# Rescheduling the head and tail of the attention phase: halved Wv split, reordered early stores, spread FFN and first-unit loads, tail row sums on VectorE

A Trainium2 kernel in raw Bass, reviewed for correctness before it was run.

## The reference

~~~python
import numpy as np
import jax
import jax.numpy as jnp
def _softmax(x, axis=-1):
    return jax.nn.softmax(x, axis=axis)
def _gelu(x):
    return jax.nn.gelu(x, approximate=True)
def _silu(x):
    return jax.nn.silu(x)
def _sigmoid(x):
    return jax.nn.sigmoid(x)
def _layernorm(x, axis=-1, eps=1e-05):
    m = jnp.mean(x, axis=axis, keepdims=True)
    v = jnp.var(x, axis=axis, keepdims=True)
    return (x - m) / jnp.sqrt(v + eps)
def _scatter_add(tgt, idx, src, axis=0):
    return tgt.at[idx].add(src)
def _segment_sum(src, seg, n):
    return jax.ops.segment_sum(src, seg, n)
kernel_name = 'mk_seq_postln_d1_jaxref_r4_6f3937'
def setup_inputs(seed: int=0):
    np.random.seed(seed)
    _w = jnp.asarray
    def _L0_attn_setup():
        import jax, jax.numpy as jnp
        import numpy as np
        D_MODEL = 256
        N_HEADS = 16
        D_HIDDEN = 1024
        BATCH = 2
        N_CTX = 512
        def _split_heads(t, n_heads):
            B, S, D = t.shape
            return t.reshape(B, S, n_heads, D // n_heads).transpose(0, 2, 1, 3)
        key = jax.random.key(seed)
        ks = jax.random.split(key, 4)
        scale = 0.02
        x = jax.random.normal(ks[0], (BATCH, N_CTX, D_MODEL), dtype=jnp.float32)
        Wk = jax.random.normal(ks[1], (D_MODEL, D_MODEL), dtype=jnp.float32) * scale
        bk = jnp.zeros((D_MODEL,), dtype=jnp.float32)
        Wv = jax.random.normal(ks[2], (D_MODEL, D_HIDDEN), dtype=jnp.float32) * scale
        bv = jnp.zeros((D_HIDDEN,), dtype=jnp.float32)
        Wf = jax.random.normal(ks[3], (D_HIDDEN, D_MODEL), dtype=jnp.float32) * scale
        bf = jnp.zeros((D_MODEL,), dtype=jnp.float32)
        return {'x': x, 'Wk': Wk, 'bk': bk, 'Wv': Wv, 'bv': bv, 'Wf': Wf, 'bf': bf}
    _L0_attn_in = _L0_attn_setup()
    def _L0_ffn_setup():
        import jax, jax.numpy as jnp
        import numpy as np
        DIM = 256
        HIDDEN = 768
        SCALE = 1.0 / 127.0
        def _dequant(w_int, dtype):
            return w_int.astype(dtype) * jnp.asarray(SCALE, dtype)
        key = jax.random.key(seed)
        k_x, k_g, k_u, k_d = jax.random.split(key, 4)
        x = jax.random.normal(k_x, (4, 512, DIM), dtype=jnp.float32)
        w_gate = jax.random.randint(k_g, (HIDDEN, DIM), -127, 128, dtype=jnp.int32)
        w_up = jax.random.randint(k_u, (HIDDEN, DIM), -127, 128, dtype=jnp.int32)
        w_down = jax.random.randint(k_d, (DIM, HIDDEN), -127, 128, dtype=jnp.int32)
        return {'x': x, 'w_gate': w_gate, 'w_up': w_up, 'w_down': w_down}
    _L0_ffn_in = _L0_ffn_setup()
    _d = {'L0_attn_x': _L0_attn_in['x'], 'L0_attn_Wk': _L0_attn_in['Wk'], 'L0_attn_bk': _L0_attn_in['bk'], 'L0_attn_Wv': _L0_attn_in['Wv'], 'L0_attn_bv': _L0_attn_in['bv'], 'L0_attn_Wf': _L0_attn_in['Wf'], 'L0_attn_bf': _L0_attn_in['bf'], 'L0_ffn_w_gate': _L0_ffn_in['w_gate'], 'L0_ffn_w_up': _L0_ffn_in['w_up'], 'L0_ffn_w_down': _L0_ffn_in['w_down']}
    _x0 = _d['L0_attn_x']
    _d['L0_attn_x'] = jax.random.normal(jax.random.fold_in(jax.random.key(seed), 1), (8, 1024, 256), dtype=_x0.dtype)
    del _x0
    return _d
def reference(L0_attn_x, L0_attn_Wk, L0_attn_bk, L0_attn_Wv, L0_attn_bv, L0_attn_Wf, L0_attn_bf, L0_ffn_w_gate, L0_ffn_w_up, L0_ffn_w_down):
    def _L0_attn_ref(x, Wk, bk, Wv, bv, Wf, bf):
        import jax, jax.numpy as jnp
        import numpy as np
        D_MODEL = 256
        N_HEADS = 16
        D_HIDDEN = 1024
        BATCH = 2
        N_CTX = 512
        def _split_heads(t, n_heads):
            B, S, D = t.shape
            return t.reshape(B, S, n_heads, D // n_heads).transpose(0, 2, 1, 3)
        B, S, D = x.shape
        H = N_HEADS
        Q = _split_heads(x, H)
        K = _split_heads(x @ Wk + bk, H)
        V = _split_heads(x @ Wv + bv, H)
        causal = jnp.tril(jnp.ones((S, S), dtype=bool))
        mask = jnp.where(causal, 0.0, -jnp.inf).astype(x.dtype)
        scores = jnp.einsum('bhqd,bhkd->bhqk', Q, K) + mask
        attn = jax.nn.softmax(scores, axis=-1)
        o = jnp.einsum('bhqk,bhkd->bhqd', attn, V)
        o = o.transpose(0, 2, 1, 3).reshape(B, S, -1)
        return x + jax.nn.gelu(o, approximate=False) @ Wf + bf
    def _L0_ffn_ref(x, w_gate, w_up, w_down):
        import jax, jax.numpy as jnp
        import numpy as np
        DIM = 256
        HIDDEN = 768
        SCALE = 1.0 / 127.0
        def _dequant(w_int, dtype):
            return w_int.astype(dtype) * jnp.asarray(SCALE, dtype)
        wg = _dequant(w_gate, x.dtype)
        wu = _dequant(w_up, x.dtype)
        wd = _dequant(w_down, x.dtype)
        gate = jnp.einsum('bsd,hd->bsh', x, wg)
        up = jnp.einsum('bsd,hd->bsh', x, wu)
        h = jax.nn.silu(gate) * up
        return jnp.einsum('bsh,dh->bsd', h, wd)
    x = L0_attn_x
    x = _layernorm(x + _L0_attn_ref(x, L0_attn_Wk, L0_attn_bk, L0_attn_Wv, L0_attn_bv, L0_attn_Wf, L0_attn_bf), axis=-1)
    x = _layernorm(x + _L0_ffn_ref(x, L0_ffn_w_gate, L0_ffn_w_up, L0_ffn_w_down), axis=-1)
    return x
_drawn_inputs = setup_inputs
def setup_inputs(seed=0):
    import zlib
    import numpy as np
    out = dict(_drawn_inputs(seed))
    spreads = {'L0_attn_bk': (0.0, 0.8), 'L0_attn_bv': (0.0, 0.372), 'L0_attn_bf': (0.0, 0.1)}
    factors = {'L0_attn_Wk': 5.078, 'L0_attn_Wv': 4.415}
    for name, (base, spread) in spreads.items():
        noise = np.random.default_rng([zlib.crc32(name.encode()), seed]).standard_normal(out[name].shape)
        drawn = base * np.exp(spread * noise) if base else spread * noise
        out[name] = jnp.asarray(drawn.astype(out[name].dtype))
    for name, factor in factors.items():
        out[name] = (out[name] * factor).astype(out[name].dtype)
    return out
~~~

## The kernel before

This version passed the check below.

Parts that the change does not touch are left out, as marked.

~~~python
from contextlib import ExitStack
import concourse.bass as bass
from concourse import mybir
F32 = mybir.dt.float32
F32R = mybir.dt.float32r
BF16 = mybir.dt.bfloat16
F16 = mybir.dt.float16
I32 = mybir.dt.int32
ALU = mybir.AluOpType
ACT = mybir.ActivationFunctionType
AX = mybir.AxisListType
P = 128
BANK = 512
MASKED = -1.0e30
EPS = 1.0e-5
HSCALE = 0.125
SQ = 32
LN_EXP = "natural_log_exp_and_others"
QSCALE = 1.0 / 127.0
HSTEP = 64
SROWS = 48
SHROWS = 2
GT = tuple((0, u) for u in range(4)) + tuple((1, u) for u in range(8))
T_USES = ((0,), (3, 1), (2, 10), (4,), (5,), (6,), (7,), (8,), (11, 9))
S_USES = (((0, 0), (2, 0)), ((4, 0),), ((5, 0),), ((1, 0), (5, 1)), ((6, 0),), ((7, 0),), ((3, 0),), ((4, 1), (6, 1)), ((7, 1),))
S_ORDER = tuple(g for use in S_USES for g in use)
NU = 9
NS = 12
NBURST = 6
RINGP = 3
LEAD = 2
PV_ORDER = (0, 1, 2, 3, 4, 5, 6, 10, 7, 8, 9, 11)
PV_AT = (2, 2, 3, 3, 4, 4, 5, 5, 6, 7, 7, 7)
O0_AT = 4
O1_AT = 8
DEN_AT = 9
DEN_COPY_AT = 10
ALONE = 2
JOB_AT = (4, 5, 6)
EARLY_AT = (0, 1, 2, 3, 7, 8, 9, 10)
EARLY_BANK = (0, 1, 0, 1, 1, 0, 1, 0)
EARLY_WAIT = (-1, 0, 1, 2, 4, 4, 5, 6)
YSCALE = 2048.0
# ... lines 44 to 55 left out
def build(nc, xT, x, Wk, bk, Wv, bv, Wf, bf, wg, wu, wd, out):
    B, D, S = xT.shape
    HV = Wv.shape[1]
    FH = wg.shape[1]
    DH = 16
    H = D // DH
    DV = HV // H
    DC = D // P
    HC = HV // P
    FC = FH // P
    NT = S // P
    PAIRS = B * H // 2
    U = BANK
    UT = U // P
    UNITS = B * S // U
    HPC = P // DH
    assert DH * 8 == P and DV * 2 == P and S == 2 * U and 3 * DH == SROWS and UT == 4
    qd = nc.dram_tensor("q_rows", (3, B, H, DH, S), F32, kind="Internal").ap()
    kd = nc.dram_tensor("k_rows", (3, B, H, DH, S), F32, kind="Internal").ap()
    vd = nc.dram_tensor("v_pairs", (PAIRS, NT, P, P), F32, kind="Internal").ap()
    od = nc.dram_tensor("o_heads", (B, HV, S), F32, kind="Internal").ap()
    sd = nc.dram_tensor("shifts", (PAIRS, 2, SHROWS, S), F32, kind="Internal").ap()
    dd = nc.dram_tensor("denominators", (PAIRS, 2, 2, BANK), F32, kind="Internal").ap()
    rd = nc.dram_tensor("reciprocals", (B, H, S), F32, kind="Internal").ap()
    with ExitStack() as ctx:
        def sb(name, shape, dt, c=ctx):
            return c.enter_context(nc.sbuf_tensor(name, shape, dt))
        def sem(name):
            return ctx.enter_context(nc.semaphore(name))
# ... lines 85 to 115 left out
        RING = 4
        qctx = ExitStack()
        Q = [sb(f"q_stack{i}", [HSTEP + SROWS + SHROWS, S], F32R, qctx) for i in range(RING)]
        qctx.close()
        dn = [dn0, sb("den_wide1", [P, HC, U], F32)]
        K = [sb(f"k_stack{i}", [HSTEP + SROWS + SHROWS, S], F32R) for i in range(RING)]
        V = [sb(f"v_pair{i}", [P, NT, P], F32) for i in range(RING)]
# ... lines 123 to 138 left out
        def q0_of(t):
            c, u = GT[t]
            return max(BANK * c, P * u)
        def width_of(t):
            return BANK * (GT[t][0] + 1) - q0_of(t)
        W = [sb(f"weights{i}", [P, 2, BANK], F32, abctx) for i in range(NU)]
        def use_of(t):
            return next(i for i, use in enumerate(T_USES) if t in use)
        def place_of(t):
            use = T_USES[use_of(t)]
            start = sum(width_of(i) for i in use[:use.index(t)])
            return slice(start, start + width_of(t))
        def weights(t):
            return W[use_of(t)][:, :, place_of(t)]
        acc0 = [sb(f"weight_sum0{i}", [P, 2, BANK], F32, abctx) for i in range(2)]
# ... lines 154 to 174 left out
        rg = [ctx.enter_context(nc.psum_tensor(f"ring{i}", [P, 2, BANK], F32)) for i in range(RINGP)]
        oo = [ctx.enter_context(nc.psum_tensor(f"o_acc{i}", [P, BANK], F32)) for i in range(2)]
# ... lines 177 to 258 left out
        JOBS = [("k", c, 0) for c in range(DC)] + [("v", i, hf) for i in range(UT) for hf in range(2)]
        NVB = len(v_banks)
        NJ = len(JOBS)
        NV = NJ - DC
        SHARE = (range(0, 3), range(3, 5), range(5, 8), range(8, 10))
        GROUPS = PAIRS // 4
# ... lines 265 to 289 left out
        MASKED_USES = tuple(i for i, use in enumerate(T_USES) if is_diag(use[0]))
        NM = len(MASKED_USES)
        def masked(t):
            return MASKED_USES.index(use_of(t)) + 1
        def max_count(j):
# ... lines 295 to 297 left out
        ADDS = (1, 2, 3, 10, 7, 8, 9, 11)
        NA = len(ADDS)
        def added(t):
            return ADDS.index(t) + 1
        STEPS_B = PAIRS + 5
        LOOP_B = (STEPS_B, 12, 4, UNITS - ALONE - 4)
        STEPS_C = UNITS + 1
        LOOP_C = (STEPS_C, 3, 2, (UNITS - 6) // 2)
# ... lines 306 to 308 left out
        def _(sp):
# ... lines 310 to 317 left out
            def store_early(a, c):
                hi, lo = ((x_hi, x_lo), (xe_hi, xe_lo))[a]
                sp.wait_ge(s_xes, a + 1)
                store_half(qd, (hi, hi, lo), s_qst if c else s_row0, a, c)
            def store_early_k(a, c):
                hi, lo = ((k_hi, k_lo), (ke_hi, ke_lo))[a]
                sp.wait_ge(s_eks, DC * a + c + 1)
                store_half(kd, (hi, lo, hi), s_kst if c else s_row0, a, c)
            def store_early_v(a, i):
                sp.wait_ge(s_eev, NV * a + 2 * (i + 1))
                put_v(a, i)
# ... lines 329 to 420 left out
            def attend(r, it):
# ... lines 422 to 433 left out
                if 1 <= r <= PAIRS:
                    move_shifts(n - 1)
                    load_shifts(r - 1, n - 1)
                if r == 0:
                    for i in range(2):
                        store_early_v(1, i)
                if r == 1:
                    for i in range(2, UT):
                        store_early_v(1, i)
                    load_v(0, 0)
                    load_v(1, 0)
                if a is not None:
                    if k == 1:
                        store_k(a)
                    if k == 2:
                        store_v(a, 0)
                        if r // 4 + ALONE + 1 < UNITS:
                            load_x(a + 1)
                    if k == 3:
                        store_v(a, 1)
                if r % 4 == 3 and 7 <= r < 4 * GROUPS + 7:
                    load_den((r - 7) // 4 + it)
                if 3 <= r < PAIRS + 3:
                    store_o(r - 3, n - 3)
                    store_den(r - 3, n - 3)
# ... lines 459 to 462 left out
                if r == 4:
                    sp.dma_start(wf_sb[:], Wf.rearrange("(c p) n -> p c n", p=P)).then_inc(s_w_in, 16)
                if r == PAIRS - 6:
                    sp.wait_ge(s_job, NJ * (UNITS - ALONE))
                    sp.wait_ge(s_xs, UNITS - ALONE)
                    sp.wait_ge(s_qst, 16 * 3 * UNITS)
                    sp.wait_ge(s_kst, 16 * 3 * UNITS)
                    for stored in s_vst:
                        sp.wait_ge(stored, 16 * UNITS)
                    for i in range(2):
                        sp.wait_ge(s_ost[i], 16 * (PAIRS // B // 2))
                    sp.wait_ge(s_rst, 16 * 2)
                    load_rest()
                    load_g(0, 0)
                if r == PAIRS - 4:
                    load_dn(0, 0)
                if r == PAIRS + 1:
                    sp.wait_ge(s_wrest, 3)
                    load_g(1, 0)
            def load_g(r, it):
                b, t0 = unit_of(r, it)
                n = r + 2 * it
                if r >= 2:
                    sp.wait_ge(s_wf, UT * (n - 1))
                    settle(sp, s_passed["sp"])
                    sp.wait_ge(s_y, UT * (n - 1))
                    settle(sp, s_passed["sp"])
                sp.dma_start(g[r % 2][:], od[bass.ds(b, 1), :, t0:t0 + U].rearrange(
                    "o (c p) t -> (o p) c t", p=P)).then_inc(s_g[r % 2], 16)
                sp.dma_start(xn[r % 2][:], x[bass.ds(n * U, U), :].rearrange(
                    "(i p) d -> p i d", p=P)).then_inc(s_xn[r % 2], 16)
            def load_dn(r, it):
                b, t0 = unit_of(r, it)
                n = r + 2 * it
                if r >= 2:
                    sp.wait_ge(s_gn, HC * (n - 1))
                    settle(sp, s_passed["sp"])
                for h in range(2):
                    sp.dma_start(dn[r % 2][DV * h:DV * (h + 1)], rd[bass.ds(b, 1), h:H:2, t0:t0 + U].rearrange(
                        "o c t -> (o c) t").partition_broadcast(DV)).then_inc(s_dn[r % 2], 16)
            def load_rest():
                sp.dma_start(wi_in[0][:].rearrange("p (c n) -> p c n", c=DC),
                             wg.rearrange("(c p) n -> p c n", p=P)).then_inc(s_w_in, 16)
                sp.dma_start(wi_in[1][:].rearrange("p (c n) -> p c n", c=DC),
                             wu.rearrange("(c p) n -> p c n", p=P)).then_inc(s_w_in, 16)
                sp.dma_start(wi_in[2][:].rearrange("p (c n) -> p c n", c=FC),
                             wd.rearrange("(c p) n -> p c n", p=P)).then_inc(s_w_in, 16)
            load_early_x(0)
            sp.dma_start(wk_in[:], Wk.rearrange("(c p) n -> p c n", p=P)).then_inc(s_wk_in, 16)
            load_early_x(1)
            sp.dma_start(wv_in[:], Wv.rearrange("(c p) n -> p c n", p=P)).then_inc(s_wv_in, 16)
            sp.dma_start(bk_sb[:], bk).then_inc(s_bk, 16)
            sp.dma_start(bv_sb[:], bv).then_inc(s_w_in, 16)
            sp.dma_start(bf_sb[:], bf.partition_broadcast(P)).then_inc(s_w_in, 16)
            store_early(0, 0)
            store_early(0, 1)
            store_early(1, 0)
            store_early_k(0, 0)
            store_early_k(1, 0)
            store_early(1, 1)
            sp.wait_ge(s_krows, 2 * RING)
            load_stacks(0, 0)
            for a in range(ALONE):
                store_early_k(a, 1)
            load_x(ALONE, True)
            for i in range(UT):
                store_early_v(0, i)
            walk(sp, *LOOP_B, attend)
            for i in range(2):
                sp.wait_ge(s_ost[i], 16 * PAIRS // 2)
            for i in range(2):
                sp.wait_ge(s_dst[i], 16 * PAIRS // 2)
            def finish(r, it):
                n = r + 2 * it
                if r + 2 < UNITS:
                    load_dn(r + 2, it)
                if r + 2 < UNITS:
                    load_g(r + 2, it)
                if r == 0:
# ... lines 542 to 550 left out
            for i in range(2):
                sp.wait_ge(s_out[i], 16 * UNITS // 2)
        @block.gpsimd
        def _(pool):
            pool.memset(ident32[:], 0.0).then_inc(s_blank, 1)
            pool.memset(causal[:], 0.0).then_inc(s_blank, 1)
            pool.wait_ge(s_blank, 2)
            pool.affine_select(out=ident32[:], in_=ident32[:], compare_op=ALU.not_equal, fill=1.0, base=0,
                               pattern=[[-1, P]], channel_multiplier=1).then_inc(s_const, 1)
            last = causal[:, BANK - P:BANK]
            pool.affine_select(out=last, in_=last, compare_op=ALU.is_ge, fill=MASKED, base=0,
                               pattern=[[-1, P]], channel_multiplier=1).then_inc(s_const, 1)
            pool.wait_ge(s_wvhi, 1)
            pool.tensor_tensor(wv_lo[:], wv_in[:], wv_hi[:].bitcast(F32), ALU.subtract).then_inc(s_wvs, 1)
            pool.wait_ge(s_const, 4)
            pool.wait_ge(s_wvs, 1)
            for i in range(RING):
                for h in range(2):
                    if i + h:
                        pool.wait_ge(s_krows, 2 * i + h)
                    low = HSTEP * h + SQ
                    pool.memset(K[i][low:HSTEP * h + SROWS + SHROWS, :].bitcast(F32), -1.0).then_inc(s_krows, 1)
            def mask(i, rt, n):
                pool.wait_ge(s_w, NU * n + i + 1)
                settle(pool, s_passed["pool"])
                if i == 0:
                    if rt >= 2:
                        pool.wait_ge(s_den, n - 1)
                        settle(pool, s_passed["pool"])
                    pool.affine_select(out=acc0[rt % 2][:, :, 0:P], in_=W[0][:, :, 0:P], compare_op=ALU.is_ge, fill=0.0,
                                       base=0, pattern=[[0, 2], [1, P]], channel_multiplier=-1)
                if len(T_USES[i]) == 1:
                    diag = W[i][:, :, 0:P]
                    pattern = [[0, 2], [1, P]]
                else:
                    step = place_of(T_USES[i][1]).start
                    diag = W[i][:, :, 0:2 * step].rearrange("p h (b q) -> p h b q", q=step)[:, :, :, 0:P]
                    pattern = [[0, 2], [0, 2], [1, P]]
                pool.affine_select(out=diag, in_=diag, compare_op=ALU.is_ge, fill=0.0, base=0,
                                   pattern=pattern, channel_multiplier=-1).then_inc(s_sel, 1)
            def split_shifts(r, n):
                pool.wait_ge(s_max, NS * (n + 1))
# ... lines 593 to 599 left out
                pool.tensor_tensor(shift_parts[:, :, 1], rowmax[r % 2][:], shift_parts[:, :, 0].bitcast(F32),
                                   ALU.subtract).then_inc(s_shp, 1)
            def x_low(a):
                pool.wait_ge(s_xhi, a + 1 - ALONE)
                settle(pool, s_passed["pool"])
                pool.tensor_tensor(x_lo[:], xt[:], x_hi[:].bitcast(F32), ALU.subtract).then_inc(s_xs, 1)
            def add(t, rt, n):
                c, u = GT[t]
                w = width_of(t)
                acc = (acc0 if c == 0 else acc1)[rt % 2]
                dst = acc[:, :, BANK - w:BANK]
                if is_diag(t):
                    pool.wait_ge(s_sel, NM * n + masked(t))
                else:
                    pool.wait_ge(s_w, NU * n + use_of(t) + 1)
                if t == 10:
                    pool.wait_ge(s_add1, 2 * (n + 1))
                elif t != 1:
                    pool.wait_ge(s_add, NA * n + added(t) - 1)
                other = W[0][:, :, BANK - w:BANK] if t == 1 else dst
                pool.tensor_tensor(dst, other, weights(t), ALU.add).then_inc(s_add, 1)
            def attend(r, it):
                n = r + RING * it
                if 1 <= r <= PAIRS:
                    split_shifts(r - 1, n - 1)
                now, m = LEAD <= r < PAIRS + LEAD, (r - LEAD, n - LEAD)
                if now:
                    mask(0, *m)
                    mask(1, *m)
                if LEAD < r <= PAIRS + LEAD:
                    add(11, r - LEAD - 1, n - LEAD - 1)
                if now:
                    mask(2, *m)
                    add(1, *m)
                    add(2, *m)
                    add(3, *m)
                if r % 4 == 0 and unit_beside(r, it) is not None:
                    x_low(unit_beside(r, it))
                if now:
                    add(10, *m)
                    add(7, *m)
                    mask(7, *m)
                    add(8, *m)
                    mask(8, *m)
                    add(9, *m)
            walk(pool, *LOOP_B, attend)
            def finish(r, it):
                if r >= 1:
                    m = r - 1 + 2 * it
                    for f in range(FC):
                        pool.wait_ge(s_hh, FC * m + f + 1)
                        pool.tensor_tensor(h_lo[:, f], h32[f % 2][:], h_hi[:, f],
                                           ALU.subtract).then_inc(s_hl, 1)
            walk(pool, *LOOP_C, finish)
        @block.tensor
        def _(pe):
            def mm(o, l, r, start, stop):
                return nc.tensor.matmul(o, l, r, start=start, stop=stop)
            def job(j, bank, x_hi, x_lo, ready):
                what, i, hf = JOBS[j]
                last = 3 * DC - 1
                for c in range(DC):
                    if what == "k":
                        cols = slice(P * i, P * (i + 1))
                        terms = ((wk_hi[:, c, cols], x_hi[:, c]), (wk_hi[:, c, cols], x_lo[:, c]),
                                 (wk_lo[:, c, cols], x_hi[:, c]))
                    else:
                        toks, cols = slice(P * i, P * (i + 1)), slice(BANK * hf, BANK * (hf + 1))
                        terms = ((x_hi[:, c, toks], wv_hi[:, c, cols]), (x_hi[:, c, toks], wv_lo[:, c, cols]),
                                 (x_lo[:, c, toks], wv_hi[:, c, cols]))
                    for k, (l, m) in enumerate(terms):
                        e = mm(bank, l, m, 3 * c + k == 0, 3 * c + k == last)
                e.then_inc(ready, 1)
            pe.wait_ge(s_wks, 1)
            for a in range(ALONE):
                pe.wait_ge(s_xes, a + 1)
                for j in range(DC):
                    job(j, k_banks[DC * a + j], *((x_hi, x_lo), (xe_hi, xe_lo))[a], s_ej)
            pe.wait_ge(s_wvs, 1)
            for v in range(NV):
                if v >= NVB:
                    pe.wait_ge(s_eev, v - NVB + 1)
                job(DC + v, v_banks[v % NVB], x_hi, x_lo, s_ej)
            pe.wait_ge(s_eks, DC * ALONE)
            pe.wait_ge(s_eev, NV - 2)
            pe.wait_ge(s_const, 4)
            pe.wait_ge(s_krows, 2 * RING)
            def job_beside(r, it, b):
                found = job_at(r, it, b)
                if found is None:
                    return
                i, a = found
                if i == 0:
                    pe.wait_ge(s_xs, a + 1 - ALONE)
                    if r >= 4:
                        wait_job_copied(pe, a - 1, NJ - 1)
                    else:
                        pe.wait_ge(s_eev, NV + 3)
                else:
                    wait_job_copied(pe, a, i - 1)
                    if NBURST * r + b == EARLY_AT[-1] + 1:
                        pe.wait_ge(s_eev, 2 * NV)
                if b in JOB_AT[:2] and r >= LEAD:
                    pe.wait_ge(s_oev, 2 * (r - LEAD + RING * it) + 1)
                job(i, oo[0][:], x_hi, x_lo, s_job)
            def score(j, r, n, it):
# ... lines 706 to 708 left out
                if r >= LEAD and NU * (r - LEAD) + j > 0:
                    pe.wait_ge(s_w, NU * (n - LEAD) + j)
                elif j >= 2:
                    pe.wait_ge(s_max, NS * n + max_count(j - 2))
# ... lines 713 to 722 left out
                e.then_inc(s_sc, 1)
            def scoreT(i, rt, n, it):
                q, k = Q[rt % RING], K[rt % RING]
                if i == 0:
                    pe.wait_ge(s_shl[rt % RING], 16 * 2 * (rt // RING + it + 1))
                if rt + LEAD < PAIRS and i >= 2:
                    pe.wait_ge(s_max, NS * (n + LEAD) + max_count(i - 2))
                elif rt + LEAD <= PAIRS and i < 2:
                    pe.wait_ge(s_max, NS * (n + LEAD - 1) + max_count(NU + i - 2))
                else:
                    pe.wait_ge(s_w, NU * n + i - 2)
# ... lines 734 to 740 left out
            def weigh(t, r, rp, n, it):
# ... lines 742 to 752 left out
                if is_diag(t):
                    pe.wait_ge(s_sel, NM * n + masked(t))
                for h in range(2):
                    e = mm(oo[c][DV * h:DV * (h + 1), BANK - width_of(t):BANK],
                           V[rp % RING][:, u, DV * h:DV * (h + 1)], weights(t)[:, h], u == 0, u == 4 * c + 3)
                e.then_inc(s_pv, 1)
            def denominators(rn, n):
                pe.wait_ge(s_oev, 2 * (n + 1))
                pe.wait_ge(s_add, NA * (n + 1))
                for h in range(2):
                    for c in range(2):
# ... lines 764 to 817 left out
            def gate_up(r, m):
# ... lines 819 to 822 left out
                for f in range(FC):
                    if r > 0 or f >= 2:
                        pe.wait_ge(s_h, FC * m + f - 1)
                    cols = slice(P * f, P * (f + 1))
                    for ps, w in ((gate_ps[f % 2], wg_sb), (up_ps[f % 2], wu_sb)):
# ... lines 828 to 831 left out
            def down(m):
                for i in range(UT):
                    for f in range(FC):
                        if i == 0:
                            pe.wait_ge(s_hl, FC * m + f + 1)
                        for k, part_ in enumerate((h_hi, h_lo)):
                            e = mm(dn_ps[:, D * i:D * (i + 1)], part_[:, f, P * i:P * (i + 1)], wd_sb[:, f],
# ... lines 839 to 858 left out
        def _(act):
            def copy(o, i):
                return nc.scalar.activation(o, i, ACT.Copy)
            act.preload_act_table_set(LN_EXP)
            def copy_v(j, a, bank):
                what, i, hf = JOBS[j]
                act.wait_ge(s_job, NJ * (a - ALONE) + j + 1)
                if hf == 0:
                    act.wait_ge(s_vst[i], 16 * a)
                copy(vs[:, i, BANK * hf:BANK * (hf + 1)], bank).then_inc(s_ev, 1)
            def x_high(a, first):
                act.wait_ge(s_xt, 16 * (a + 1 - ALONE))
                if first:
                    act.wait_ge(s_ej, DC * ALONE + NV)
                else:
                    act.wait_ge(s_job, NJ * (a - ALONE))
                if first:
                    act.wait_ge(s_row0, 16 * 6 * ALONE)
                act.wait_ge(s_qst, 16 * 3 * a)
                copy(x_hi[:], xt[:]).then_inc(s_xhi, 1)
            def k_high(c, a, bank):
                act.wait_ge(s_job, NJ * (a - ALONE) + c + 1)
                act.wait_ge(s_kst, 16 * 3 * a)
                nc.scalar.activation(k_hi[:, c], bank, ACT.Identity, bias=bk_sb[:, c:c + 1]).then_inc(s_khi, 1)
            def copy_early_v(a, v, bank):
                what, i, hf = JOBS[DC + v]
                act.wait_ge(s_ej, DC * ALONE + NV * a + v + 1)
                if a and hf == 0:
                    act.wait_ge(s_vst[i], 16 * a)
                copy(vs[:, i, BANK * hf:BANK * (hf + 1)], bank).then_inc(s_eev, 1)
            act.wait_ge(s_wv_in, 16)
            copy(wv_hi[:], wv_in[:]).then_inc(s_wvhi, 1)
            for v in range(NV):
                copy_early_v(0, v, v_banks[v % NVB])
            act.wait_ge(s_wks, 1)
            act.wait_ge(s_wvs, 1)
            act.wait_ge(s_const, 4)
            def exponent(i, rt, n):
                act.wait_ge(s_st, NU * n + i + 1)
                if rt >= 1:
                    act.wait_ge(s_pv, NS * (n - 1) + max(PV_ORDER.index(t) for t in T_USES[i]) + 1)
                    if i in (3, 4, 5):
                        act.wait_ge(s_add1, 2 * (n - 1) + (1 if i < 5 else 2))
                    else:
                        act.wait_ge(s_add, NA * (n - 1) + max(added(max(t, 1)) for t in T_USES[i]))
                nc.scalar.activation(W[i][:], bank_of("t", i)[:], ACT.Exp).then_inc(s_w, 1)
            def copy_o(c, ro, n, it):
                act.wait_ge(s_pv, NS * n + (NS if c else 4))
                if c == 0 and ro >= 2:
                    act.wait_ge(s_ost[ro % 2], 16 * (ro // 2 + (RING // 2) * it))
                copy(osb[ro % 2][:, BANK * c:BANK * (c + 1)], oo[c][:]).then_inc(s_oev, 1)
            def copy_den(rn, n, it):
                act.wait_ge(s_den, n + 1)
                if rn >= 2:
                    act.wait_ge(s_dst[rn % 2], 16 * (rn // 2 + (RING // 2) * it))
                copy(den_sb[rn % 2][:], oo[1][:]).then_inc(s_dev, 1)
            def gelus(r, n, slices=range(HC)):
                for c in slices:
# ... lines 917 to 952 left out
            def finish(r, it):
                n = r + 2 * it
                if r >= 1:
# ... lines 956 to 960 left out
                    for f in range(FC + 1):
                        if f < FC:
                            act.wait_ge(s_gu, FC * m + f + 1)
                            nc.scalar.activation(sg[f % 2][:], gate_ps[f % 2], ACT.Silu,
                                                 scale=QSCALE / YSCALE).then_inc(s_si, 1)
                        if f > 0:
                            if f == 1 and r >= 2:
                                act.wait_ge(s_dn_ps, UT * m)
                            act.wait_ge(s_h, FC * m + f)
                            copy(h_hi[:, f - 1], h32[(f - 1) % 2][:]).then_inc(s_hh, 1)
                if r + 1 < UNITS:
                    gelus(r + 1, n + 1)
# ... lines 973 to 980 left out
        def _(dve):
# ... lines 982 to 984 left out
            def split_wk():
                dve.wait_ge(s_wk_in, 16)
                v.tensor_copy(wk_hi[:], wk_in[:]).then_inc(s_w_hi, 1)
                dve.wait_ge(s_w_hi, 1)
                v.tensor_tensor(wk_lo[:], wk_in[:], wk_hi[:].bitcast(F32), ALU.subtract).then_inc(s_wks, 1)
            def split_early_x(a):
                landed, hi, lo = ((xt, x_hi, x_lo), (xt_e, xe_hi, xe_lo))[a]
                dve.wait_ge(s_xe[a], 16)
                v.tensor_copy(hi[:], landed[:]).then_inc(s_xeh, 1)
                dve.wait_ge(s_xeh, a + 1)
                v.tensor_tensor(lo[:], landed[:], hi[:].bitcast(F32), ALU.subtract).then_inc(s_xes, 1)
            def split_early_k(a, c):
                hi, lo = ((k_hi, k_lo), (ke_hi, ke_lo))[a]
                bank = k_banks[DC * a + c]
                dve.wait_ge(s_ej, DC * a + c + 1)
                v.tensor_scalar(hi[:, c], bank, bk_sb[:, c:c + 1], None, ALU.add).then_inc(s_ekh, 1)
                dve.wait_ge(s_ekh, DC * a + c + 1)
                v.scalar_tensor_tensor(lo[:, c], bank, bk_sb[:, c:c + 1], hi[:, c].bitcast(F32),
                                       ALU.add, ALU.subtract).then_inc(s_eks, 1)
            def ffn_weights():
                dve.wait_ge(s_w_in, 16 * 6)
                for dst, src in ((wg_sb, wi_in[0]), (wu_sb, wi_in[1]), (wd_sb, wi_in[2])):
                    v.tensor_copy(dst[:].rearrange("p c n -> p (c n)"), src[:]).then_inc(s_wrest, 1)
            def k_part2(a, c, bank):
                dve.wait_ge(s_khi, DC * (a - ALONE) + c + 1)
                v.scalar_tensor_tensor(k_lo[:, c], bank, bk_sb[:, c:c + 1], k_hi[:, c].bitcast(F32),
                                       ALU.add, ALU.subtract).then_inc(s_ks, 1)
            split_early_x(0)
            split_wk()
# ... lines 1014 to 1039 left out
            def shift_turn(r, n):
# ... lines 1041 to 1043 left out
                settle(dve, s_passed["dve"])
                v.transpose(shiftT[:].bitcast(F32),
                            shift_parts[:].rearrange("p h m u -> p (h m u)").bitcast(F32)).then_inc(s_shs, 1)
            def begin_sum(rt, n):
                dve.wait_ge(s_w, NU * n + use_of(5) + 1)
                if rt >= 2:
                    dve.wait_ge(s_den, n - 1)
                v.tensor_tensor(acc1[rt % 2][:], weights(4), weights(5), ALU.add).then_inc(s_add1, 1)
            def carry_sum(rt, n):
                dve.wait_ge(s_w, NU * n + use_of(6) + 1)
                dve.wait_ge(s_add1, 2 * n + 1)
                v.tensor_tensor(acc1[rt % 2][:], acc1[rt % 2][:], weights(6), ALU.add).then_inc(s_add1, 1)
            def reciprocals(i, first):
                dve.wait_ge(s_dcl, 16 * (i + 1))
                if not first:
                    dve.wait_ge(s_rst, 16 * i)
                v.reciprocal(den_r[:], den_c[:]).then_inc(s_rec, 1)
            def norm(r, it, slices):
                n = r + 2 * it
                for c in slices:
                    if c == 0:
                        dve.wait_ge(s_dn[r % 2], 32 * (r // 2 + it + 1))
                        dve.wait_ge(s_g[r % 2], 16 * (r // 2 + it + 1))
                    v.tensor_tensor(g[r % 2][:, c], g[r % 2][:, c], dn[r % 2][:, c], ALU.mult).then_inc(s_gn, 1)
            def attend(r, it):
                n = r + RING * it
                a, k = unit_beside(r, it), r % 4
                for b in range(NBURST):
                    ended = job_ended(r, it, b)
                    if ended and ended[0] < DC:
                        k_part2(ended[1], ended[0], oo[0][:])
                    if b == 4 and LEAD <= r < PAIRS + LEAD:
                        carry_sum(r - LEAD, n - LEAD)
                    for what, j in uses(b):
                        if what == "s" and r < PAIRS:
                            top(j, r, n)
                    if b == 2 and LEAD <= r < PAIRS + LEAD:
                        begin_sum(r - LEAD, n - LEAD)
                    if b == 1 and 1 <= r <= PAIRS:
                        shift_turn(r - 1, n - 1)
                    if b in (2, 4) and r == PAIRS:
                        norm(0, 0, range(2 * b - 4, 2 * b))
                    if b == 0 and r == PAIRS:
                        ffn_weights()
                    if b == 0 and k == 0 and 8 <= r < 4 * GROUPS + 4:
                        reciprocals((r - 8) // 4 + it, r == 8)
            walk(dve, *LOOP_B, attend)
            wf_ps, yt_ps, dn_ps = (rg[i][:].rearrange("p h n -> p (h n)") for i in (0, 1, 1))
            up_ps = [rg[2][:, 1], oo[1][:]]
            def statistics(i, src, made_, count):
                dve.wait_ge(made_, count)
                return v.bn_stats(stats[:, i], src)
            def finish(r, it):
                n = r + 2 * it
                w, f0 = r < UNITS, r >= 1
                def add_x(tiles):
                    for i in tiles:
                        dve.wait_ge(s_wf, UT * n + (i | 1) + 1)
                        v.tensor_tensor(y_pre[:, i], wf_ps[:, D * i:D * (i + 1)], xn[r % 2][:, i],
                                        ALU.add).then_inc(s_y, 1)
                if f0:
                    m = n - 1
                    for c in range(DC):
                        dve.wait_ge(s_yh, DC * m + c + 1)
                        v.scalar_tensor_tensor(y_lo[:, c], yt_ps[:, BANK * c:BANK * (c + 1)], YSCALE, y_hi[:, c],
                                               ALU.mult, ALU.subtract).then_inc(s_yl, 1)
                if w:
                    dve.wait_ge(s_xn[r % 2], 16 * (r // 2 + it + 1))
                    v.scalar_tensor_tensor(xn[r % 2][:], xn[r % 2][:], 2.0,
                                           bf_sb[:].unsqueeze(1).to_broadcast([P, UT, D]),
                                           ALU.mult, ALU.add).then_inc(s_x2, 1)
                    dve.wait_ge(s_x2, n + 1)
                    if r > 0:
                        dve.wait_ge(s_yn, UT * n)
                    add_x((0, 1))
                if f0:
                    if r >= 2:
                        dve.wait_ge(s_zn, UT * m)
                    for f in range(FC):
                        dve.wait_ge(s_si, FC * m + f + 1)
                        if r >= 2 or f >= 2:
                            dve.wait_ge(s_hl, FC * m + f - 1)
                        v.scalar_tensor_tensor(h32[f % 2][:], up_ps[f % 2], QSCALE * HSCALE / YSCALE, sg[f % 2][:],
                                               ALU.mult, ALU.mult).then_inc(s_h, 1)
# ... lines 1128 to 1136 left out
                if f0:
                    for i in range(UT):
                        dve.wait_ge(s_dn_ps, UT * m + (i | 1) + 1)
                        v.scalar_tensor_tensor(z_pre[:, i], dn_ps[:, D * i:D * (i + 1)], QSCALE / HSCALE,
                                               y[(r - 1) % 2][:, i], ALU.mult, ALU.add).then_inc(s_z, 1)
                if f0:
                    for i in range(UT):
# ... lines 1144 to 1153 left out
                v.scalar_tensor_tensor(newt[:, 0, sl], mv[:, sl, 1], EPS, rstd0[:, sl],
                                       ALU.add, ALU.mult).then_inc(s_nw, 1)
                dve.wait_ge(s_nw, 4 * n + 1)
                v.tensor_tensor(newt[:, 1, sl], newt[:, 0, sl], rstd0[:, sl], ALU.mult).then_inc(s_nw, 1)
                dve.wait_ge(s_nw, 4 * n + 2)
                v.tensor_scalar(newt[:, 2, sl], newt[:, 1, sl], -0.5, 1.5, ALU.mult, ALU.add).then_inc(s_nw, 1)
                dve.wait_ge(s_nw, 4 * n + 3)
                v.tensor_tensor(rstd[:, sl], newt[:, 2, sl], rstd0[:, sl], ALU.mult).then_inc(s_nw, 1)
                dve.wait_ge(s_nw, 4 * n + 4)
                if w:
                    for i in range(UT):
                        v.tensor_scalar(y[r % 2][:, i], y_pre[:, i], mv[:, i, 0:1], rstd[:, i:i + 1],
                                        ALU.subtract, ALU.mult).then_inc(s_yn, 1)
                if r == 0:
                    reciprocals(GROUPS - 1, False)
                if f0:
                    if r >= 3:
                        dve.wait_ge(s_out[(r - 1) % 2], 16 * ((r - 1) // 2 + it))
                    for i in range(UT):
                        a = UT + i
                        v.tensor_scalar(z[(r - 1) % 2][:, i], z_pre[:, i], mv[:, a, 0:1], rstd[:, a:a + 1],
                                        ALU.subtract, ALU.mult).then_inc(s_zn, 1)
            walk(dve, *LOOP_C, finish)
def kernel(**inputs):
# ... lines 1178 to 1192 left out
    args = [nc.dram_tensor(f"in_{n}", v.shape, mybir.dt.from_np(v.dtype), kind="ExternalInput").ap()
            for n, v in arrays.items()]
    out = nc.dram_tensor("out", (x.shape[0] * x.shape[1], x.shape[2]), F32, kind="ExternalOutput").ap()
# ... lines 1196 to 1199 left out
~~~

## The change

The change shortens the start and the end of the attention phase. At the start, the high/low split of `Wv` goes by 512-column halves so the first V job can begin sooner, the constant rows of the key stacks are filled before it, and early V and K stores are interleaved. At the end, the FFN weight loads and the first unit's loads are spread over several steps, and `norm` moves one step later. For the last two pairs VectorE, which has no more row maxima to take, does the three first-half row sums that GpSimd did.

~~~diff
--- before.py
+++ after.py
@@ -442,9 +442,9 @@
                         store_early_v(1, i)
                     load_v(0, 0)
                     load_v(1, 0)
                 if a is not None:
-                    if k == 1:
+                    if k == 1 and r > 1 or r == 3:
                         store_k(a)
                     if k == 2:
                         store_v(a, 0)
                         if r // 4 + ALONE + 1 < UNITS:
@@ -471,11 +471,14 @@
                         sp.wait_ge(stored, 16 * UNITS)
                     for i in range(2):
                         sp.wait_ge(s_ost[i], 16 * (PAIRS // B // 2))
                     sp.wait_ge(s_rst, 16 * 2)
-                    load_rest()
+                    load_rest((0, 1))
+                if r == PAIRS - 5:
+                    load_rest((2,))
+                if r == PAIRS - 4:
                     load_g(0, 0)
-                if r == PAIRS - 4:
+                if r == PAIRS - 2:
                     load_dn(0, 0)
                 if r == PAIRS + 1:
                     sp.wait_ge(s_wrest, 3)
                     load_g(1, 0)
@@ -499,15 +502,12 @@
                     settle(sp, s_passed["sp"])
                 for h in range(2):
                     sp.dma_start(dn[r % 2][DV * h:DV * (h + 1)], rd[bass.ds(b, 1), h:H:2, t0:t0 + U].rearrange(
                         "o c t -> (o c) t").partition_broadcast(DV)).then_inc(s_dn[r % 2], 16)
-            def load_rest():
-                sp.dma_start(wi_in[0][:].rearrange("p (c n) -> p c n", c=DC),
-                             wg.rearrange("(c p) n -> p c n", p=P)).then_inc(s_w_in, 16)
-                sp.dma_start(wi_in[1][:].rearrange("p (c n) -> p c n", c=DC),
-                             wu.rearrange("(c p) n -> p c n", p=P)).then_inc(s_w_in, 16)
-                sp.dma_start(wi_in[2][:].rearrange("p (c n) -> p c n", c=FC),
-                             wd.rearrange("(c p) n -> p c n", p=P)).then_inc(s_w_in, 16)
+            def load_rest(which):
+                for i in which:
+                    sp.dma_start(wi_in[i][:].rearrange("p (c n) -> p c n", c=(DC, DC, FC)[i]),
+                                 (wg, wu, wd)[i].rearrange("(c p) n -> p c n", p=P)).then_inc(s_w_in, 16)
             load_early_x(0)
             sp.dma_start(wk_in[:], Wk.rearrange("(c p) n -> p c n", p=P)).then_inc(s_wk_in, 16)
             load_early_x(1)
             sp.dma_start(wv_in[:], Wv.rearrange("(c p) n -> p c n", p=P)).then_inc(s_wv_in, 16)
@@ -521,13 +521,15 @@
             store_early_k(1, 0)
             store_early(1, 1)
             sp.wait_ge(s_krows, 2 * RING)
             load_stacks(0, 0)
-            for a in range(ALONE):
-                store_early_k(a, 1)
+            store_early_v(0, 0)
+            store_early_k(0, 1)
+            store_early_v(0, 1)
+            store_early_k(1, 1)
+            store_early_v(0, 2)
             load_x(ALONE, True)
-            for i in range(UT):
-                store_early_v(0, i)
+            store_early_v(0, 3)
             walk(sp, *LOOP_B, attend)
             for i in range(2):
                 sp.wait_ge(s_ost[i], 16 * PAIRS // 2)
             for i in range(2):
@@ -559,18 +561,20 @@
                                pattern=[[-1, P]], channel_multiplier=1).then_inc(s_const, 1)
             last = causal[:, BANK - P:BANK]
             pool.affine_select(out=last, in_=last, compare_op=ALU.is_ge, fill=MASKED, base=0,
                                pattern=[[-1, P]], channel_multiplier=1).then_inc(s_const, 1)
-            pool.wait_ge(s_wvhi, 1)
-            pool.tensor_tensor(wv_lo[:], wv_in[:], wv_hi[:].bitcast(F32), ALU.subtract).then_inc(s_wvs, 1)
             pool.wait_ge(s_const, 4)
-            pool.wait_ge(s_wvs, 1)
             for i in range(RING):
                 for h in range(2):
                     if i + h:
                         pool.wait_ge(s_krows, 2 * i + h)
                     low = HSTEP * h + SQ
                     pool.memset(K[i][low:HSTEP * h + SROWS + SHROWS, :].bitcast(F32), -1.0).then_inc(s_krows, 1)
+            for hf in range(2):
+                cols = slice(BANK * hf, BANK * (hf + 1))
+                pool.wait_ge(s_wvhi, hf + 1)
+                pool.tensor_tensor(wv_lo[:, :, cols], wv_in[:, :, cols], wv_hi[:, :, cols].bitcast(F32),
+                                   ALU.subtract).then_inc(s_wvs, 1)
             def mask(i, rt, n):
                 pool.wait_ge(s_w, NU * n + i + 1)
                 settle(pool, s_passed["pool"])
                 if i == 0:
@@ -613,8 +617,10 @@
                 else:
                     pool.wait_ge(s_w, NU * n + use_of(t) + 1)
                 if t == 10:
                     pool.wait_ge(s_add1, 2 * (n + 1))
+                    if rt >= PAIRS - 2:
+                        pool.wait_ge(s_add, NA * n + added(3))
                 elif t != 1:
                     pool.wait_ge(s_add, NA * n + added(t) - 1)
                 other = W[0][:, :, BANK - w:BANK] if t == 1 else dst
                 pool.tensor_tensor(dst, other, weights(t), ALU.add).then_inc(s_add, 1)
@@ -629,11 +635,11 @@
                 if LEAD < r <= PAIRS + LEAD:
                     add(11, r - LEAD - 1, n - LEAD - 1)
                 if now:
                     mask(2, *m)
-                    add(1, *m)
-                    add(2, *m)
-                    add(3, *m)
+                    if r < PAIRS:
+                        for t in (1, 2, 3):
+                            add(t, *m)
                 if r % 4 == 0 and unit_beside(r, it) is not None:
                     x_low(unit_beside(r, it))
                 if now:
                     add(10, *m)
@@ -674,10 +680,11 @@
             for a in range(ALONE):
                 pe.wait_ge(s_xes, a + 1)
                 for j in range(DC):
                     job(j, k_banks[DC * a + j], *((x_hi, x_lo), (xe_hi, xe_lo))[a], s_ej)
-            pe.wait_ge(s_wvs, 1)
             for v in range(NV):
+                if v < 2:
+                    pe.wait_ge(s_wvs, v + 1)
                 if v >= NVB:
                     pe.wait_ge(s_eev, v - NVB + 1)
                 job(DC + v, v_banks[v % NVB], x_hi, x_lo, s_ej)
             pe.wait_ge(s_eks, DC * ALONE)
@@ -886,13 +893,15 @@
                 if a and hf == 0:
                     act.wait_ge(s_vst[i], 16 * a)
                 copy(vs[:, i, BANK * hf:BANK * (hf + 1)], bank).then_inc(s_eev, 1)
             act.wait_ge(s_wv_in, 16)
-            copy(wv_hi[:], wv_in[:]).then_inc(s_wvhi, 1)
+            for hf in range(2):
+                cols = slice(BANK * hf, BANK * (hf + 1))
+                copy(wv_hi[:, :, cols], wv_in[:, :, cols]).then_inc(s_wvhi, 1)
             for v in range(NV):
                 copy_early_v(0, v, v_banks[v % NVB])
             act.wait_ge(s_wks, 1)
-            act.wait_ge(s_wvs, 1)
+            act.wait_ge(s_wvs, 2)
             act.wait_ge(s_const, 4)
             def exponent(i, rt, n):
                 act.wait_ge(s_st, NU * n + i + 1)
                 if rt >= 1:
@@ -1052,8 +1061,16 @@
             def carry_sum(rt, n):
                 dve.wait_ge(s_w, NU * n + use_of(6) + 1)
                 dve.wait_ge(s_add1, 2 * n + 1)
                 v.tensor_tensor(acc1[rt % 2][:], acc1[rt % 2][:], weights(6), ALU.add).then_inc(s_add1, 1)
+            def first_half_sum(rt, n):
+                for t in (1, 2, 3):
+                    w = width_of(t)
+                    dst = acc0[rt % 2][:, :, BANK - w:BANK]
+                    dve.wait_ge(s_sel, NM * n + masked(t))
+                    dve.wait_ge(s_add, NA * n + added(t) - 1)
+                    v.tensor_tensor(dst, W[0][:, :, BANK - w:BANK] if t == 1 else dst, weights(t), ALU.add
+                                    ).then_inc(s_add, 1)
             def reciprocals(i, first):
                 dve.wait_ge(s_dcl, 16 * (i + 1))
                 if not first:
                     dve.wait_ge(s_rst, 16 * i)
@@ -1076,15 +1093,17 @@
                         carry_sum(r - LEAD, n - LEAD)
                     for what, j in uses(b):
                         if what == "s" and r < PAIRS:
                             top(j, r, n)
+                    if b == 2 and PAIRS <= r < PAIRS + LEAD:
+                        first_half_sum(r - LEAD, n - LEAD)
                     if b == 2 and LEAD <= r < PAIRS + LEAD:
                         begin_sum(r - LEAD, n - LEAD)
                     if b == 1 and 1 <= r <= PAIRS:
                         shift_turn(r - 1, n - 1)
-                    if b in (2, 4) and r == PAIRS:
-                        norm(0, 0, range(2 * b - 4, 2 * b))
-                    if b == 0 and r == PAIRS:
+                    if b in (3, 4) and r == PAIRS + 1:
+                        norm(0, 0, range(4 * b - 12, 4 * b - 8))
+                    if b == 1 and r == PAIRS:
                         ffn_weights()
                     if b == 0 and k == 0 and 8 <= r < 4 * GROUPS + 4:
                         reciprocals((r - 8) // 4 + it, r == 8)
             walk(dve, *LOOP_B, attend)
~~~

## The check

The check is the build for the chip, then a run in the instruction-level simulator with its race detector on. The run must end, and the outputs must be finite and agree with the reference within bounds. The ways it can end:

A. it passes
B. a data race: two accesses to the same memory (SBUF, PSUM or DRAM) that nothing orders, a PSUM bank conflict among them
C. a semaphore race: a wait that different increments can meet, or an increment or clear that is not ordered with a wait and can change what the wait sees
D. deadlock or hang: instructions wait on each other for ever, whether the build finds the cycle, the simulator stops, or the run times out
E. NaN or inf turns up in an output or on the way
F. wrong values: finite, but they differ from the reference by more than the check allows
G. a read of memory that was never written or still holds another tile's data, or an access out of bounds
H. the build refuses the kernel: no space, an operand or instruction that the hardware rules do not allow, or a check of the builder such as low-precision accumulation
I. the chip stops the program with an error

## The review, before the run

Sizes used: PAIRS = 64, UNITS = 16, NA = 8, NM = 5, NU = 9. Loop B has 12 leading steps, 4 × 10 looped steps, and a tail of steps 52 to 68. All `r == PAIRS…` tests fall in that tail.

**`s_add` now has two producers (pairs 62 and 63).** `ADDS` gives 1, 2, 3, 10, 7, 8, 9, 11 the counts 1 to 8.
- For pair 62, VectorE's t=1 waits `NA * n + added(t) - 1` = 496, which is GpSimd's `add(11)` of pair 61. Its t=2 and t=3 wait 497 and 498.
- GpSimd's t=10 has the new wait `NA * n + added(3)` = 499. After it 7, 8, 9 and 11 chain to 504, and pair 63's t=1 waits 504.
- The increments are totally ordered, so no threshold can be met by the wrong one. `r < PAIRS` on GpSimd and `PAIRS <= r < PAIRS + LEAD` on VectorE partition the pairs exactly.

**Data under those sums.**
- t=1 reads `W[0]` columns 128–511 and `W[1]`. `s_sel` at masked(1) = 2 follows GpSimd's masks, which waited `s_w`.
- `acc0[rt % 2]` was last read by PE `denominators` two pairs earlier. `mask(0)` waits `s_den` ≥ n-1 before the `s_sel` VectorE needs.
- The copy into `acc0[:, :, 0:P]` does not overlap VectorE's 128–511.
- ScalarE overwrites `W[0]`, `W[1]`, `W[2]` after `s_add` counts 1, 3, 4 of the previous pair, which cover VectorE's reads. `denominators` waits for all 8.

**Cycles in the tail.** `first_half_sum(62)` needs masks 0 to 2 and `add(11, 61)`. GpSimd issues all of these before `add(10)`, the first GpSimd instruction that waits for `first_half_sum(62)`. `shift_turn(63)` stands before `ffn_weights` at b == 1, so the last shifts are not held up. No cycle found.

**`norm(0, 0)` at step 65.** `range(4 * b - 12, 4 * b - 8)` gives 0–3 and 4–7, all eight slices. `load_g` at step 60 and `load_dn` at step 62 precede it on SP. The risk is ScalarE's first `gelus`, whose call is not shown. If it stood before pair 63's exponentials it would wait for a `norm` that waits for them. Gelu and exp use different table sets (the Trainium skill, "ScalarE: Activation LUTs"), so it should follow the last exponential.

**FFN loads.** `s_w_in` still reaches 96 from six transfers. All of the step-58 waits still precede the loads, which only move later. `load_g(1, 0)` still waits `s_wrest` = 3.

**Halved Wv split.** PE's v=0 uses hf=0 and waits `s_wvs` 1. v=1 uses hf=1 and waits 2. GpSimd waits `s_wvhi` 1 and then 2, and each count comes from one in-order engine. The halves share no bytes. ScalarE's wait before its exponentials rises to 2, protecting whatever replaces `wv_in`.

**Stack fill before the split.** This place deserves the least trust. SP's `s_krows` wait used to imply that `wv_in` had been read, and now it does not. If a K or Q stack shared bytes with `wv_in`, the `memset` or `load_stacks(0, 0)` would race. K and V come from the main context; Q shares only with `den_wide1` (16 KiB against 4 × 4 KiB). ScalarE's waits on `s_wks` and `s_wvs` before writing `W` suggest that the early inputs lie under `W`. GpSimd also waits `s_const` 4 before the split. The two increments not shown are not in ScalarE's visible code, so VectorE presumably makes them, and its visible early work needs only the K jobs. Those do not wait for `s_wvs`.

**Early stores.** `store_early_v(0, i)` waits `s_eev`, fed by PE and ScalarE without SP's later transfers. `load_x` now follows `s_eev` ≥ 6, also independent of it. `k_high` of unit 2 still waits `s_kst` 96, and `x_high` waits `s_row0` 192.

**`store_k` for unit 2 at step 3.** `k == 1 and r > 1 or r == 3` stores every unit once. The next user, `k_high` of unit 3, needs 144 at step 4.

**Shapes and numerics.** The slices match in width, all start on partition 0, and the sums are the same fp32 adds in the same order. No new PSUM access appears.

A 0.83, B 0.06, C 0.02, D 0.05, E 0.005, F 0.015, G 0.01, H 0.005, I 0.005

Forecast: A

## The result

The version failed with a data race.

~~~text
RaceCondition: Serialization hazard (Pool instruction with Q7 core 0 writing SBUF partitions 96-111 then Pool instruction with Q7 core 6 writing SBUF partitions 96-111): the earlier instruction is Pool instruction #17 and engine Pool is only synchronized with Pool instructions through #16 when the current instruction issues; two Q7 cores both reading, or both writing, the same 16 SBUF partitions at the same time can corrupt data and hang the Pool engine (seen on trn2 hardware). Make the Pool engine wait for the earlier instruction's completion before it issues the current one.
Earlier instruction:
I-1642 :  PL Memset wait:S[k_shift_rows_set]>=7 out=[dt.float32@k_stack3_set+98304:[[1024, 18], [1, 1024]]] mode=Const constant=3212836864  update:S[k_shift_rows_set]++1
Current instruction:
I-1644 :  PL TensorTensor wait:S[wv_hi_ready]>=1 out=[dt.float32r@wv_lo_set:[[2048, 128], [1024, 2], [1, 512]]] in=[dt.float32@wv_in_set:[[2048, 128], [1024, 2], [1, 512]], dt.float32@wv_hi_set:[[2048, 128], [1024, 2], [1, 512]]] op=AluOpType.subtract  update:S[wv_split]++1
~~~

## The repair

A later version passed the same check. Against the failing version:

~~~diff
--- before.py
+++ after.py
@@ -356,19 +356,19 @@
                     "h o t v -> (o t) h v"), vs[:, i].rearrange("t (h v) -> t h v", v=P)
                     ).then_inc(s_vst[i], 16)
             def load_stacks(r, it):
                 n = r + RING * it
                 slot = r % RING
                 if r == 0:
                     sp.wait_ge(s_row0, 16 * 6 * ALONE)
                 elif r % 4 == 0:
                     for stored in (s_qst, s_kst):
-                        sp.wait_ge(stored, 16 * 3 * (min(r // 4 + 2, UNITS) + it))
+                        sp.wait_ge(stored, 16 * 3 * (min(r // 4 + 2, UNITS) + it if r > 4 else ALONE))
                         settle(sp, s_passed["sp"])
                 if r >= RING:
                     sp.wait_ge(s_st, NU * (n - RING + 1))
                     settle(sp, s_passed["sp"])
                 for stack, rows in ((Q, qd), (K, kd)):
                     for h in range(2):
                         sp.dma_start(stack[slot][HSTEP * h:HSTEP * h + SROWS, :].bitcast(F32),
                                      rows.rearrange("m b h d t -> m (b h) d t")[:, bass.ds(2 * n + h, 1)].rearrange(
                                          "m o d t -> (o d) m t")).then_inc(s_stack[slot], 16)
@@ -563,23 +563,27 @@
             pool.affine_select(out=last, in_=last, compare_op=ALU.is_ge, fill=MASKED, base=0,
                                pattern=[[-1, P]], channel_multiplier=1).then_inc(s_const, 1)
             pool.wait_ge(s_const, 4)
             for i in range(RING):
                 for h in range(2):
                     if i + h:
                         pool.wait_ge(s_krows, 2 * i + h)
                     low = HSTEP * h + SQ
                     pool.memset(K[i][low:HSTEP * h + SROWS + SHROWS, :].bitcast(F32), -1.0).then_inc(s_krows, 1)
+            pool.wait_ge(s_krows, 2 * RING)
             for hf in range(2):
                 cols = slice(BANK * hf, BANK * (hf + 1))
                 pool.wait_ge(s_wvhi, hf + 1)
+                if hf:
+                    pool.wait_ge(s_wvs, hf)
                 pool.tensor_tensor(wv_lo[:, :, cols], wv_in[:, :, cols], wv_hi[:, :, cols].bitcast(F32),
                                    ALU.subtract).then_inc(s_wvs, 1)
+            pool.wait_ge(s_wvs, 2)
             def mask(i, rt, n):
                 pool.wait_ge(s_w, NU * n + i + 1)
                 settle(pool, s_passed["pool"])
                 if i == 0:
                     if rt >= 2:
                         pool.wait_ge(s_den, n - 1)
                         settle(pool, s_passed["pool"])
                     pool.affine_select(out=acc0[rt % 2][:, :, 0:P], in_=W[0][:, :, 0:P], compare_op=ALU.is_ge, fill=0.0,
                                        base=0, pattern=[[0, 2], [1, P]], channel_multiplier=-1)
~~~

## Which parts matter

Each of these was run through the same check:

- only the part of the repair at lines 365 to 365 (from `sp.wait_ge(stored, 16 * 3 * (min(r // 4 + 2, UNITS) + it))`) of the failing version: failed with a data race, as before
- only the part of the repair at lines 572 to 572 (from `for hf in range(2):`) of the failing version: deadlocked ("DeadlockException: Deadlock detected! / simulate(): machine quiescent with 5 timeline(s) still parked — deadlock: /   core 0 I-11457: parked on SemWait { wait: SyncWait { sync_type: semaphore, id: 146, ant_name: Some("scores_ready"), wait_mode: sem_ge_imm, wait_value: Some(37), wait_reg: None }, receive_overhead_ns: 11 }")
- only the part of the repair at lines 575 to 577 (from `pool.tensor_tensor(wv_lo[:, :, cols], wv_in[:, :, cols], wv_hi[:, :, c`) of the failing version: failed with a data race, as before
- the repair without its part at lines 365 to 365 (from `sp.wait_ge(stored, 16 * 3 * (min(r // 4 + 2, UNITS) + it))`) of the failing version: deadlocked ("DeadlockException: Deadlock detected! / simulate(): machine quiescent with 5 timeline(s) still parked — deadlock: /   core 0 I-11459: parked on SemWait { wait: SyncWait { sync_type: semaphore, id: 146, ant_name: Some("scores_ready"), wait_mode: sem_ge_imm, wait_value: Some(37), wait_reg: None }, receive_overhead_ns: 11 }")
- the repair without its part at lines 572 to 572 (from `for hf in range(2):`) of the failing version: failed with a data race, as before
- the repair without its part at lines 575 to 577 (from `pool.tensor_tensor(wv_lo[:, :, cols], wv_in[:, :, cols], wv_hi[:, :, c`) of the failing version: passed the check

## Why

**The race.** The change moved the eight `K` stack memsets in front of the `wv_lo` subtraction on GpSimd. It also removed `pool.wait_ge(s_wvs, 1)`, which had stood between the two groups when the subtraction came first. No wait for the memsets' completion was put at the new boundary.

The memset loop orders itself. Each memset after the first is preceded by `pool.wait_ge(s_krows, 2 * i + h)`. The tool's earlier instruction writes `k_stack3_set+98304:[[1024, 18], [1, 1024]]`. Offset 98304 / 1024 is partition 96, and `low = HSTEP * h + SQ` is 64 + 32 = 96 for h = 1. So it is i = 3, h = 1, the eighth and last memset, with wait 2 * 3 + 1 = 7. That wait proves only the first seven complete, which fits "synchronized with Pool instructions through #16" when this one is #17.

The eighth raises `s_krows` to 8, and GpSimd does not wait for 8 before it goes on. The next GpSimd instruction is the hf = 0 subtraction, behind `pool.wait_ge(s_wvhi, hf + 1)`, that is `>=1`. ScalarE makes that increment after copying half of `Wv`, and the copy does not depend on any memset.

By the message, the memset starting at partition 96 has Q7 core 0 write partitions 96-111. The 128-partition subtraction has core 6 write the same partitions. Program order does not order two Q7 cores. The two tensors need not share a byte: the hazard is two cores writing one 16-partition group at once.

**The repair of the race.** `pool.wait_ge(s_krows, 2 * RING)` before the `hf` loop waits for 8, so the last memset is complete before the subtraction issues. This is a cure. Without it the race remains, and with it alone the run no longer reports the race.

**A second fault behind the first.** With only that line the kernel deadlocked, parked on `scores_ready` at 37. `S_USES` has nine groups, so if `scores_ready` is `s_sc`, then 37 = 4 * 9 + 1 is the first score of pair 4.

In code order on SP, the waiter is `load_stacks(4, 0)`, which waits for `s_kst` at 16 * 3 * min(3, 16) = 144. The early stores give 96. The holder is `store_k` of unit 2, which the changed condition `k == 1 and r > 1 or r == 3` moved from step 1 to step 3. The call of `load_stacks(4, 0)` is not printed. That it comes before that store on SP is inferred from the runs. SP then waits for a transfer it would itself issue later.

The repair's `if r > 4 else ALONE` alters only the r = 4 case and lowers the threshold to 96. This is sound: with S = 1024 and 512-token units, pairs 0 to 7 belong to batch 0, which units 0 and 1 fill. The repair without this part deadlocked. This part alone still raced.

**Lines that do not matter to the check.** `if hf: pool.wait_ge(s_wvs, hf)` and the closing `pool.wait_ge(s_wvs, 2)` are not needed: the repair without them passed. Both halves use all 128 partitions from partition 0, so each partition group keeps its core.

**Not settled.** The deadlock output shown names one of the five parked timelines and not its engine. Whether partitions 112-113 would be reported too was not run.

## On a chip

It could do harm: the tool message says such overlapping writes "can corrupt data and hang the Pool engine (seen on trn2 hardware)", and the Trainium skill's "GPSIMD Engine Reference" says consecutive Pool instructions are no barrier between the Q7 cores, though its measured case is a stale read. The deadlock behind it rests on the code and the runs: if SP waits for a store it issues later, a chip would hang too.

## The review in hindsight

The review picked the right spot, "Stack fill before the split. This place deserves the least trust", and then asked only about shared bytes. It wrote "If a K or Q stack shared bytes with `wv_in`, the `memset` or `load_stacks(0, 0)` would race", and closed the matter once the tensors looked separate. That assumed two consecutive GpSimd instructions can conflict only through shared bytes.

The visible code argued against this. The memsets wait for each other through `s_krows` on the same engine, although each writes a different region. The deleted `pool.wait_ge(s_wvs, 1)` had ordered the subtraction before the first memset. Reading the new boundary the same way shows a memset starting at partition 96, a 128-partition subtraction next, and only a ScalarE semaphore between them.

On `store_k` the review checked one later user, `k_high` of unit 3, and stopped. The wait in `load_stacks` that the move broke stood in lines left out above, so no fault attaches to that.

## What to carry to other kernels

When GpSimd instructions are reordered, check each new neighbouring pair for a completion wait, even where the tensors share no bytes: if their start partitions differ, different Q7 cores may write the same 16 partitions. In a chain of same-engine waits, look at the last link, whose completion may be awaited only by other engines. When a store moves later on a queue, list every wait on its semaphore on that same queue, since one that counts the moved store and now comes before it stops the queue. After a fix, expect that a first reported fault may hide a second one.
